# A change to a kernel

A Trainium2 kernel in Tile for eight cores. Each change is traced through the code before it is run; then its result is given, and at the end why.

## The inputs

From the reference program:

~~~python
kernel_name = 'mk_decoder_postln_d1_seqx_r4_9a6dfa'
~~~

The reference program's inputs, by name, type and shape, before any split over the cores:

~~~text
x: bfloat16 [16, 256, 512]
ctx_2048: bfloat16 [16, 256, 512]
L0_attn_Wq: bfloat16 [512, 512]
L0_attn_bq: bfloat16 [512]
L0_attn_Bq: bfloat16 [16, 512]
L0_attn_Aq: bfloat16 [512, 16]
L0_attn_Wk: bfloat16 [512, 512]
L0_attn_bk: bfloat16 [512]
L0_attn_Bk: bfloat16 [16, 512]
L0_attn_Ak: bfloat16 [512, 16]
L0_attn_Wv: bfloat16 [512, 512]
L0_attn_bv: bfloat16 [512]
L0_attn_Bv: bfloat16 [16, 512]
L0_attn_Av: bfloat16 [512, 16]
L0_attn_Wo: bfloat16 [512, 512]
L0_attn_bo: bfloat16 [512]
L0_attn_Bo: bfloat16 [16, 512]
L0_attn_Ao: bfloat16 [512, 16]
L0_xattn_decay: bfloat16 [1, 16, 1]
L0_ffn_w1: bfloat16 [2048, 512]
L0_ffn_b1: bfloat16 [2048]
L0_ffn_ln_g: bfloat16 [2048]
L0_ffn_ln_b: bfloat16 [2048]
L0_ffn_w2: bfloat16 [512, 2048]
L0_ffn_b2: bfloat16 [512]
~~~

## The kernel

This version passes the check below. Lines that stand in the diff are not repeated here, as marked.

~~~python
from concourse import mybir
from concourse.masks import make_identity
CORES = ("core_a", "core_b", "hbm")
def input_shard_spec():
    return {
        "x": (CORES, None, None),
        "ctx_2048": (CORES, None, None),
        "L0_ffn_w1": (CORES, None),
        "L0_ffn_w2": (None, CORES),
    }
def kernel(tc, ins, outs):
    nc = tc.nc
    dt = mybir.dt
    BF, F32, F16 = dt.bfloat16, dt.float32, dt.float16
    A = mybir.AluOpType
    AF = mybir.ActivationFunctionType
    X = mybir.AxisListType.X
    V, S, G, T = nc.vector, nc.scalar, nc.gpsimd, nc.tensor
    EPS = 1e-5
    FMAX = 3.4028235e38
    ALL = [list(range(8))]
    out = outs[0]
    x, ctx = ins["x"], ins["ctx_2048"]
    W = {w: ins[f"L0_attn_W{w}"] for w in "qkvo"}
    bias = {w: ins[f"L0_attn_b{w}"] for w in "qkvo"}
# ... lines 26 to 415 stand in the diff
~~~

## The check

Each version is built for the chip and then run in the instruction-level simulator with its race detector on. The run must end, and the outputs must be finite and agree with the reference within bounds. A version can fail by a data race, a semaphore race, a deadlock, NaN or inf, wrong values, a read of memory that it has not written, or a refusal by the build. The simulator fills memory that was never written with NaN and refuses most reads of bytes that still belong to an earlier tile. Tile gives a tile its slot at its first write; tiles of one tag take their slots in the order in which the code first writes them, while other ready work may be reordered; a deadlock over slots is found when the kernel is built.

## Change 1, to the kernel above

~~~diff
--- before.py
+++ after.py
@@ -26,390 +26,469 @@
     LB = {w: ins[f"L0_attn_B{w}"] for w in "qkvo"}
     LA = {w: ins[f"L0_attn_A{w}"] for w in "qkvo"}
     import contextlib
+    def run(*gens):
+        live = [[g, n, 0] for g, n in gens]
+        while live:
+            live.sort(key=lambda e: e[2])
+            e = live[0]
+            try:
+                next(e[0])
+                e[2] += 1.0 / e[1]
+            except StopIteration:
+                live.remove(e)
     with contextlib.ExitStack() as es:
         sb = es.enter_context(tc.sbuf_pool(name="sb", bufs=1))
         wk = es.enter_context(tc.sbuf_pool(name="wk", bufs=2))
         st = es.enter_context(tc.sbuf_pool(name="st", bufs=4))
         ps = es.enter_context(tc.psum_pool(name="ps", bufs=1))
         es.enter_context(nc.allow_low_precision(reason="bf16 tiles"))
-        def big(dtype=F32, shape=(128, 1024)):
-            return ps.tile(list(shape), dtype, tag="big", bufs=3, name="big")
-        def sm(dtype=F32, shape=(128, 512)):
-            return ps.tile(list(shape), dtype, tag="sm", bufs=2, name="sm")
-        w1n = sb.tile([128, 2, 512], BF, name="w1n")
-        nc.sync.dma_start(out=w1n[:], in_=ins["L0_ffn_w1"][:].rearrange("(t p) d -> p t d", p=128))
-        w2n = sb.tile([128, 4, 256], BF, name="w2n")
-        nc.scalar.dma_start(out=w2n[:], in_=ins["L0_ffn_w2"][:].rearrange("(t p) d -> p t d", p=128))
-        xn = []
-        for b in range(2):
-            t_ = sb.tile([128, 2, 512], BF, name=f"xn{b}")
-            nc.sync.dma_start(out=t_[:], in_=x[b].rearrange("(t p) d -> p t d", p=128))
-            xn.append(t_)
+        def S2(shape=(128, 1024), dtype=F32):
+            return ps.tile(list(shape), dtype, tag="S", bufs=2, name="S")
+        def pt(shape=(128, 4, 128), dtype=BF):
+            return ps.tile(list(shape), dtype, tag="t", bufs=2, name="t")
+        def acc(shape=(128, 512), dtype=F32):
+            return ps.tile(list(shape), dtype, tag="acc", bufs=1, name="acc")
+        def load(eng, shape, src, name, **kw):
+            t_ = sb.tile(shape, BF, name=name, **kw)
+            eng.dma_start(out=t_[:], in_=src)
+            return t_
+        xn, cn, Wn = [None, None], [None, None], {}
+        Q1, Q2 = nc.sync, nc.gpsimd
+        tok = lambda v: v.rearrange("(t p) d -> p t d", p=128)
+        xn[0] = load(Q1, [128, 2, 512], tok(x[0]), "xn0")
         Bt = sb.tile([128, 512], BF, name="Bt")
-        At = sb.tile([128, 4, 4, 32], BF, name="At")
-        G.memset(At[:], 0.0)
         Ar = sb.tile([128, 4, 4, 16], BF, name="Ar")
-        Wn = {}
         for i, w in enumerate("qkvo"):
-            nc.scalar.dma_start(out=Bt[32 * i:32 * i + 16, :], in_=LB[w][:, :])
-            nc.scalar.dma_start(out=Ar[:, i], in_=LA[w][:].rearrange("(p t) r -> p t r", t=4))
+            S.dma_start(out=Ar[:, i], in_=LA[w][:].rearrange("(p t) r -> p t r", t=4))
+        Wn["q"] = load(Q1, [128, 4, 512], tok(W["q"][:]), "Wnq", tag="wnhs", bufs=4)
         for i, w in enumerate("qkvo"):
-            Wn[w] = sb.tile([128, 4, 512], BF, tag="wnhs", bufs=4, name=f"Wn{w}")
-            (nc.sync if i % 2 == 0 else nc.scalar).dma_start(out=Wn[w][:], in_=W[w][:].rearrange("(t p) d -> p t d", p=128))
+            S.dma_start(out=Bt[32 * i:32 * i + 16, :], in_=LB[w][:, :])
+        Wn["k"] = load(Q1, [128, 4, 512], tok(W["k"][:]), "Wnk", tag="wnhs", bufs=4)
+        w1n = load(Q1, [128, 2, 512], tok(ins["L0_ffn_w1"][:]), "w1n")
+        w2n = load(Q1, [128, 4, 256], tok(ins["L0_ffn_w2"][:]), "w2n")
+        bq1 = load(S, [1, 512], bias["q"][:].partition_broadcast(1), "bq1")
+        Wn["v"] = load(Q1, [128, 4, 512], tok(W["v"][:]), "Wnv", tag="wnhs", bufs=4)
+        xn[1] = load(Q1, [128, 2, 512], tok(x[1]), "xn1")
         rows = sb.tile([8, 128], BF, name="rows")
         dec = sb.tile([4, 4], BF, name="dec")
-        nc.sync.dma_start(out=dec[:], in_=ins["L0_xattn_decay"][0].rearrange("(c g) u -> c (g u)", g=4))
-        nc.sync.dma_start(out=rows[4:8, :], in_=bias["q"][:].rearrange("(t p) -> t p", p=128))
-        cn = []
+        Q1.dma_start(out=dec[:], in_=ins["L0_xattn_decay"][0].rearrange("(c g) u -> c (g u)", g=4))
+        Q1.dma_start(out=rows[4:8, :], in_=bias["v"][:].rearrange("(t p) -> t p", p=128))
+        Wn["o"] = load(Q1, [128, 4, 512], tok(W["o"][:]), "Wno", tag="wnhs", bufs=4)
         for b in range(2):
-            t_ = sb.tile([128, 2, 512], BF, name=f"cn{b}")
-            nc.sync.dma_start(out=t_[:], in_=ctx[b].rearrange("(t p) d -> p t d", p=128))
-            cn.append(t_)
-        bvb = sb.tile([128, 512], BF, name="bvb")
-        nc.scalar.dma_start(out=bvb[:], in_=bias["v"][:].partition_broadcast(128))
-        bo1 = sb.tile([1, 512], BF, name="bo1")
-        nc.scalar.dma_start(out=bo1[:], in_=bias["o"][:].partition_broadcast(1))
-        b1r = sb.tile([2, 2048], BF, name="b1r")
-        nc.scalar.dma_start(out=b1r[:], in_=ins["L0_ffn_b1"][:].partition_broadcast(2))
-        b2b = sb.tile([128, 512], BF, name="b2b")
-        nc.scalar.dma_start(out=b2b[:], in_=ins["L0_ffn_b2"][:].partition_broadcast(128))
-        gb = sb.tile([128, 2048], BF, name="gb")
-        nc.sync.dma_start(out=gb[:], in_=ins["L0_ffn_ln_g"][:].partition_broadcast(128))
-        bb = sb.tile([128, 2048], BF, name="bb")
-        nc.sync.dma_start(out=bb[:], in_=ins["L0_ffn_ln_b"][:].partition_broadcast(128))
+            cn[b] = load(Q1, [128, 2, 512], tok(ctx[b]), f"cn{b}")
+        bo1 = load(Q1, [1, 512], bias["o"][:].partition_broadcast(1), "bo1")
+        b1r = load(Q1, [1, 2048], ins["L0_ffn_b1"][:].partition_broadcast(1), "b1r")
+        b2b = load(Q1, [128, 512], ins["L0_ffn_b2"][:].partition_broadcast(128), "b2b")
+        gb = load(Q1, [128, 2048], ins["L0_ffn_ln_g"][:].partition_broadcast(128), "gb")
+        bb = load(Q1, [128, 2048], ins["L0_ffn_ln_b"][:].partition_broadcast(128), "bb")
         idb = sb.tile([128, 128], BF, name="idb")
         make_identity(nc, idb[:])
         idh = sb.tile([128, 128], F16, name="idh")
         V.tensor_copy(out=idh[:], in_=idb[:])
+        At = sb.tile([128, 4, 4, 32], BF, name="At")
+        V.memset(At[:], 0.0)
         ones = sb.tile([128, 128], F32, name="ones")
         V.memset(ones[:], 1.0)
-        onesb = sb.tile([1, 128], BF, name="onesb")
+        onesb = sb.tile([1, 256], BF, name="onesb")
         V.memset(onesb[:], 1.0)
-        ex = sb.tile([128, 4], F32, name="ex")
-        V.memset(ex[:], -0.5)
+        ex = sb.tile([128, 2], F32, name="ex")
+        V.memset(ex[:, 0:1], -0.5)
+        V.memset(ex[:, 1:2], 0.5)
+        c1536 = sb.tile([128, 1], F32, name="c1536")
+        V.memset(c1536[:], 1536.0)
         sel4 = sb.tile([128, 4], BF, name="sel4")
         V.tensor_reduce(out=sel4[:], in_=idb[:].rearrange("p (g c) -> p c g", c=32)[:, 0:4, :], axis=X, op=A.add)
         sel = sb.tile([128, 4, 128], BF, name="sel")
         V.tensor_copy(out=sel[:], in_=sel4[:].unsqueeze(2).to_broadcast([128, 4, 128]))
-        c1536 = sb.tile([128, 1], F32, name="c1536")
-        V.memset(c1536[:], 1536.0)
-        asum = sb.tile([128, 2], F32, name="asum")
-        V.tensor_reduce(out=asum[:, 0:1], in_=w1n[:].rearrange("p a b -> p (a b)"), axis=X, op=A.add, apply_absolute_value=True)
-        V.tensor_reduce(out=asum[:, 1:2], in_=w2n[:].rearrange("p a b -> p (a b)"), axis=X, op=A.add, apply_absolute_value=True)
-        p_ = sm()
-        T.matmul(p_[0:1, 0:2], lhsT=ones[:, 0:1], rhs=asum[:], start=True, stop=True)
-        mysum = sb.tile([1, 2], F32, name="mysum")
-        V.tensor_copy(out=mysum[:], in_=p_[0:1, 0:2])
-        allsum = sb.tile([1, 8, 2], F32, name="allsum")
-        with tc.collective(replica_groups=ALL, shared_outs=[allsum[:]], sems=1) as cc:
-            (s0,) = cc.sems
-            inc = cc.remote_dma_broadcast_einops(allsum[:], mysum[:], remote_sem=s0, repeat="R p f -> S p R f")
-            cc.wait_inc(s0, 16, acquire=[allsum[:]])
-        p_ = sm()
-        T.matmul(p_[:, 0:16], lhsT=ones[0:1, :], rhs=allsum[:].rearrange("p r f -> p (r f)"), start=True, stop=True)
-        mw = sb.tile([128, 2], F32, name="mw")
-        V.tensor_reduce(out=mw[:], in_=p_[:, 0:16].rearrange("p (r f) -> p f r", f=2), axis=X, op=A.add)
-        V.tensor_scalar(out=mw[:], in0=mw[:], scalar1=1.0 / (2048 * 512), scalar2=1e-5, op0=A.mult, op1=A.max)
-        thr = sb.tile([128, 2], F32, name="thr")
-        V.tensor_scalar(out=thr[:], in0=mw[:], scalar1=0.5, scalar2=None, op0=A.mult)
-        nthr = sb.tile([128, 2], F32, name="nthr")
-        V.tensor_scalar(out=nthr[:], in0=mw[:], scalar1=-0.5, scalar2=None, op0=A.mult)
-        mw127 = sb.tile([128, 2], F32, name="mw127")
-        V.tensor_scalar(out=mw127[:], in0=mw[:], scalar1=1.0 / 127.0, scalar2=None, op0=A.mult)
-        snd = wk.tile([128, 2048], BF, tag="h", name="snd")
-        for i, wn in enumerate((w1n, w2n)):
-            wf = wn[:].rearrange("p a b -> p (a b)")
-            neg = wk.tile([128, 1024], BF, tag="u", name="neg")
-            V.tensor_scalar(out=neg[:], in0=wf, scalar1=nthr[:, i:i + 1], scalar2=None, op0=A.is_lt)
-            ter = wk.tile([128, 1024], BF, tag="x2f", name="ter")
-            V.scalar_tensor_tensor(out=ter[:], in0=wf, scalar=thr[:, i:i + 1], in1=neg[:], op0=A.is_gt, op1=A.subtract)
-            pb = sm(BF, (128, 1024))
-            for a in range(4 if i == 0 else 2):
-                for c in range(2 if i == 0 else 4):
-                    src = ter[:, c * 512 + a * 128:c * 512 + a * 128 + 128] if i == 0 else ter[:, c * 256 + a * 128:c * 256 + a * 128 + 128]
-                    o_ = (a * 256 + c * 128) if i == 0 else (a * 512 + c * 128)
-                    T.transpose(pb[:, o_:o_ + 128], src, idb[:])
-            V.tensor_copy(out=snd[:, i * 1024:(i + 1) * 1024], in_=pb[:])
-        wg = sb.tile([128, 8, 2048], BF, name="wg")
-        with tc.collective(replica_groups=ALL, shared_outs=[wg[:]], sems=1) as cc:
-            (s0,) = cc.sems
-            cc.remote_dma_broadcast_einops(wg[:], snd[:], remote_sem=s0, repeat="R p f -> S p R f")
-            cc.wait_inc(s0, 16, acquire=[wg[:]])
-        for i in range(4):
-            G.tensor_copy(out=At[:, :, i, 0:16], in_=Ar[:, i])
-        ATt = sb.tile([128, 512], BF, name="ATt")
-        pb = sm(BF, (128, 4, 128))
-        for t_ in range(4):
-            T.transpose(pb[:, t_], At[:, t_].rearrange("p w r -> p (w r)"), idb[:])
-        V.tensor_scalar(out=ATt[:].rearrange("q (p t) -> q t p", t=4), in0=pb[:], scalar1=0.5, scalar2=None, op0=A.mult)
-        V.tensor_copy(out=rows[0:4, :].rearrange("c (g r) -> c g r", r=32), in_=dec[:].unsqueeze(2).to_broadcast([4, 4, 32]))
-        pb = sm(BF, (128, 8))
-        T.transpose(pb[:], rows[:], idb[0:8, 0:8])
-        cols = sb.tile([128, 8], F32, name="cols")
-        V.tensor_copy(out=cols[:], in_=pb[:])
-        xT = []
-        for b in range(2):
-            t_ = sb.tile([128, 4, 256], BF, name=f"xT{b}")
-            for q in range(2):
-                pb = sm(BF, (128, 4, 128))
-                for c in range(4):
-                    T.transpose(pb[:, c], xn[b][:, q, c * 128:(c + 1) * 128], idb[:])
-                V.tensor_copy(out=t_[:, :, q * 128:(q + 1) * 128], in_=pb[:])
-            xT.append(t_)
-        WT = {}
-        for i, w in enumerate("qkvo"):
-            WT[w] = sb.tile([128, 4, 512], F16, name=f"WT{w}")
-            for d2 in range(2):
-                pw = big(F32, (128, 2, 512))
-                for k in range(2):
-                    d = 2 * d2 + k
-                    for o in range(4):
-                        T.matmul(pw[:, k, o * 128:(o + 1) * 128], lhsT=Wn[w][:, o, d * 128:(d + 1) * 128], rhs=idb[:], start=(o == 0), stop=False, skip_group_check=True)
-                    T.matmul(pw[:, k], lhsT=Bt[32 * i:32 * i + 16, d * 128:(d + 1) * 128], rhs=ATt[32 * i:32 * i + 16, :], start=False, stop=True, skip_group_check=True)
-                if d2 == 0:
-                    S.copy(out=WT[w][:, 0:2], in_=pw[:])
-                else:
-                    V.tensor_copy(out=WT[w][:, 2:4], in_=pw[:])
-        rp = []
-        for b in range(2):
-            sqT = wk.tile([128, 4, 256], F32, tag="h", name="sqT")
-            for q in range(2):
-                pb = sm(BF, (128, 4, 128))
-                for c in range(4):
-                    T.transpose(pb[:, c], cn[b][:, q, c * 128:(c + 1) * 128], idb[:])
-                S.activation(out=sqT[:, :, q * 128:(q + 1) * 128], in_=pb[:], func=AF.Square, scale=2.0 ** -10)
-            rT = wk.tile([128, 4, 256], BF, tag="oT", name="rT")
-            for c in range(4):
-                V.tensor_tensor_scan(out=rT[:, c], data0=cols[:, c:c + 1].to_broadcast([128, 256]), data1=sqT[:, c], initial=0.0, op0=A.mult, op1=A.add)
-            for q in range(2):
-                pb = sm(BF, (128, 4, 128))
-                for c in range(4):
-                    T.transpose(pb[:, c], rT[:, c, q * 128:(q + 1) * 128], idb[:])
-                r_ = sb.tile([128, 512], BF, name=f"rp{b}{q}")
-                V.tensor_scalar(out=r_[:], in0=pb[:].rearrange("p a b -> p (a b)"), scalar1=2.0 ** -20, scalar2=2.0 ** 50, op0=A.add, op1=A.min)
-                rp.append(r_)
         mts, vas = [], []
         for b in range(2):
             mt = sb.tile([128, 2, 4, 32], BF, name=f"mt{b}")
             G.memset(mt[:], 0.0)
             mts.append(mt)
-            for q in range(2):
-                va = sb.tile([128, 16, 33], BF, name=f"va{b}{q}")
-                G.memset(va[:, :, 32:33], 1.0)
-                vas.append(va)
-        def attention(b):
-            qk = {}
-            for wi, w in enumerate("qk"):
-                qk[w] = sb.tile([128, 4, 256], F16, name=f"{w}T{b}")
-                for h2 in range(2):
-                    pq = sm(F32, (128, 2, 256))
+            va = sb.tile([128, 2, 16, 33], BF, name=f"va{b}")
+            G.memset(va[:, :, :, 32:33], 1.0)
+            vas.append(va)
+        xT, WT, rp = [None, None], {}, [None] * 4
+        qk = {}
+        WG = {}
+        def xpose(b):
+            t_ = sb.tile([128, 4, 256], BF, name=f"xT{b}")
+            xT[b] = t_
+            for q in range(2):
+                pb = pt()
+                for c in range(4):
+                    T.transpose(pb[:, c], xn[b][:, q, c * 128:(c + 1) * 128], idb[:])
+                V.tensor_copy(out=t_[:, :, q * 128:(q + 1) * 128], in_=pb[:])
+                yield
+        ATt = sb.tile([128, 512], BF, name="ATt")
+        def lora_a():
+            for i in range(4):
+                V.tensor_copy(out=At[:, :, i, 0:16], in_=Ar[:, i])
+            pb = pt()
+            for t_ in range(4):
+                T.transpose(pb[:, t_], At[:, t_].rearrange("p w r -> p (w r)"), idb[:])
+            V.tensor_scalar(out=ATt[:].rearrange("q (p t) -> q t p", t=4), in0=pb[:], scalar1=0.5, scalar2=None, op0=A.mult)
+            yield
+        def wprep(w):
+            i = "qkvo".index(w)
+            WT[w] = sb.tile([128, 4, 512], F16, name=f"WT{w}")
+            for d2 in range(2):
+                pw_ = S2((128, 2, 512))
+                for k in range(2):
+                    d = 2 * d2 + k
+                    for o in range(4):
+                        T.matmul(pw_[:, k, o * 128:(o + 1) * 128], lhsT=Wn[w][:, o, d * 128:(d + 1) * 128], rhs=idb[:], start=(o == 0), stop=False, skip_group_check=True)
+                    T.matmul(pw_[:, k], lhsT=Bt[32 * i:32 * i + 16, d * 128:(d + 1) * 128], rhs=ATt[32 * i:32 * i + 16, :], start=False, stop=True, skip_group_check=True)
+                if d2 == 0 or w == "o":
+                    S.copy(out=WT[w][:, 2 * d2:2 * d2 + 2], in_=pw_[:])
+                else:
+                    V.tensor_copy(out=WT[w][:, 2:4], in_=pw_[:])
+                yield
+        def proj(b):
+            for w in "qk":
+                t_ = sb.tile([128, 4, 256], F16, name=f"{w}T{b}")
+                qk[w, b] = t_
+                p = S2((128, 4, 256))
+                for o in range(4):
+                    for d in range(4):
+                        T.matmul(p[:, o], lhsT=WT[w][:, d, o * 128:(o + 1) * 128], rhs=xT[b][:, d], start=(d == 0), stop=(d == 3 and w == "k"))
+                    if w == "q":
+                        T.matmul(p[:, o], lhsT=bq1[:, o * 128:(o + 1) * 128], rhs=onesb[:], start=False, stop=True)
+                S.copy(out=t_[:], in_=p[:])
+                yield
+        def projv(b):
+            p = S2((128, 2, 512))
+            for q in range(2):
+                for d in range(4):
+                    T.matmul(p[:, q], lhsT=xT[b][:, d, q * 128:(q + 1) * 128], rhs=WT["v"][:, d], start=(d == 0), stop=(d == 3))
+            S.copy(out=vas[b][:, :, :, 0:32], in_=p[:].rearrange("p t (h e) -> p t h e", e=32))
+            yield
+        def absum():
+            asum = sb.tile([128, 2], F32, name="asum")
+            jk = wk.tile([128, 1024], BF, name="u")
+            for i, wn in enumerate((w1n, w2n)):
+                S.activation(out=jk[:], in_=wn[:].rearrange("p a b -> p (a b)"), func=AF.Abs, accum_out=asum[:, i:i + 1])
+            p_ = pt((1, 2), F32)
+            T.matmul(p_[:], lhsT=ones[:, 0:1], rhs=asum[:], start=True, stop=True)
+            mysum = sb.tile([1, 2], F32, name="mysum")
+            V.tensor_copy(out=mysum[:], in_=p_[:])
+            allsum = sb.tile([1, 8, 2], F32, name="allsum")
+            with tc.collective(replica_groups=ALL, shared_outs=[allsum[:]], sems=1) as cc:
+                (s0,) = cc.sems
+                cc.remote_dma_broadcast_einops(allsum[:], mysum[:], remote_sem=s0, repeat="R p f -> S p R f")
+                cc.wait_inc(s0, 16, acquire=[allsum[:]])
+            WG["sum"] = allsum
+            yield
+        def ternary():
+            p_ = pt((128, 16), F32)
+            T.matmul(p_[:], lhsT=ones[0:1, :], rhs=WG["sum"][:].rearrange("p r f -> p (r f)"), start=True, stop=True)
+            mw = sb.tile([128, 2], F32, name="mw")
+            V.tensor_reduce(out=mw[:], in_=p_[:].rearrange("p (r f) -> p f r", f=2), axis=X, op=A.add)
+            V.tensor_scalar(out=mw[:], in0=mw[:], scalar1=1.0 / (2048 * 512), scalar2=1e-5, op0=A.mult, op1=A.max)
+            thr = sb.tile([128, 2], F32, name="thr")
+            V.tensor_scalar(out=thr[:], in0=mw[:], scalar1=0.5, scalar2=None, op0=A.mult)
+            nthr = sb.tile([128, 2], F32, name="nthr")
+            V.tensor_scalar(out=nthr[:], in0=mw[:], scalar1=-0.5, scalar2=None, op0=A.mult)
+            mw127 = sb.tile([128, 2], F32, name="mw127")
+            V.tensor_scalar(out=mw127[:], in0=mw[:], scalar1=1.0 / 127.0, scalar2=None, op0=A.mult)
+            imw = sb.tile([128, 2], F32, name="imw")
+            V.reciprocal(out=imw[:], in_=mw127[:])
+            WG["mw127"], WG["imw"] = mw127, imw
+            snd = wk.tile([128, 2048], BF, tag="h", name="snd")
+            for i, wn in enumerate((w1n, w2n)):
+                wf = wn[:].rearrange("p a b -> p (a b)")
+                neg = wk.tile([128, 1024], BF, tag="u", name="neg")
+                G.tensor_scalar(out=neg[:], in0=wf, scalar1=nthr[:, i:i + 1], scalar2=None, op0=A.is_lt)
+                ter = wk.tile([128, 1024], BF, tag="x2f", name="ter")
+                V.scalar_tensor_tensor(out=ter[:], in0=wf, scalar=thr[:, i:i + 1], in1=neg[:], op0=A.is_gt, op1=A.subtract)
+                pb = pt((128, 1024))
+                for a in range(4 if i == 0 else 2):
+                    for c in range(2 if i == 0 else 4):
+                        src = ter[:, c * 512 + a * 128:c * 512 + a * 128 + 128] if i == 0 else ter[:, c * 256 + a * 128:c * 256 + a * 128 + 128]
+                        o_ = (a * 256 + c * 128) if i == 0 else (a * 512 + c * 128)
+                        T.transpose(pb[:, o_:o_ + 128], src, idb[:])
+                V.tensor_copy(out=snd[:, i * 1024:(i + 1) * 1024], in_=pb[:])
+                yield
+            wg = sb.tile([128, 8, 2048], BF, name="wg")
+            with tc.collective(replica_groups=ALL, shared_outs=[wg[:]], sems=1) as cc:
+                (s0,) = cc.sems
+                cc.remote_dma_broadcast_einops(wg[:], snd[:], remote_sem=s0, repeat="R p f -> S p R f")
+                cc.wait_inc(s0, 16, acquire=[wg[:]])
+            WG["wg"] = wg
+            yield
+        cols = sb.tile([128, 8], F32, name="cols")
+        def decay_cols():
+            V.tensor_copy(out=rows[0:4, :].rearrange("c (g r) -> c g r", r=32), in_=dec[:].unsqueeze(2).to_broadcast([4, 4, 32]))
+            pb = pt((128, 8))
+            T.transpose(pb[:], rows[:], idb[0:8, 0:8])
+            V.tensor_copy(out=cols[:], in_=pb[:])
+            yield
+        beff = sb.tile([1, 512], F16, name="beff")
+        def bias_row():
+            bvc = sb.tile([128, 4], F16, name="bvc")
+            V.tensor_copy(out=bvc[:], in_=cols[:, 4:8])
+            p = acc((1, 512))
+            for d in range(4):
+                T.matmul(p[:], lhsT=bvc[:, d:d + 1], rhs=WT["o"][:, d], start=(d == 0), stop=False)
+            T.matmul(p[:], lhsT=onesb[:, 0:1], rhs=bo1[:], start=False, stop=True)
+            S.copy(out=beff[:], in_=p[:])
+            yield
+        def recur(b):
+            sqT = wk.tile([128, 4, 256], F32, tag="h", name="sqT")
+            for q in range(2):
+                pb = pt()
+                for c in range(4):
+                    T.transpose(pb[:, c], cn[b][:, q, c * 128:(c + 1) * 128], idb[:])
+                S.activation(out=sqT[:, :, q * 128:(q + 1) * 128], in_=pb[:], func=AF.Square, scale=2.0 ** -10)
+                yield
+            rT = wk.tile([128, 4, 256], BF, tag="y", name="rT")
+            for c in range(4):
+                V.tensor_tensor_scan(out=rT[:, c], data0=cols[:, c:c + 1].to_broadcast([128, 256]), data1=sqT[:, c], initial=0.0, op0=A.mult, op1=A.add)
+                if c % 2:
+                    yield
+            for q in range(2):
+                pb = pt()
+                for c in range(4):
+                    T.transpose(pb[:, c], rT[:, c, q * 128:(q + 1) * 128], idb[:])
+                r_ = sb.tile([128, 512], BF, name=f"rp{b}{q}")
+                V.tensor_scalar(out=r_[:], in0=pb[:].rearrange("p a b -> p (a b)"), scalar1=2.0 ** -20, scalar2=2.0 ** 50, op0=A.add, op1=A.min)
+                rp[2 * b + q] = r_
+                yield
+        mTs, ats = [None, None], {}
+        def pass1(b):
+            qT, kT, mt = qk["q", b], qk["k", b], mts[b]
+            for c in range(4):
+                for g2 in range(2):
+                    p1 = S2((128, 2, 2, 256))
+                    for q in range(2):
+                        for gi in range(2):
+                            g = g2 * 2 + gi
+                            T.matmul(p1[:, gi, q], lhsT=qT[32 * g:32 * g + 32, c, q * 128:(q + 1) * 128], rhs=kT[32 * g:32 * g + 32, c], start=True, stop=True)
+                    V.tensor_reduce(out=mt[:, :, 2 * g2:2 * g2 + 2, c], in_=p1[:].rearrange("p g q k -> p q g k"), axis=X, op=A.max)
+                    yield
+            mT = sb.tile([128, 256], BF, name=f"mT{b}")
+            pb = pt((128, 256))
+            for q in range(2):
+                T.transpose(pb[:, q * 128:(q + 1) * 128], mt[:, q].rearrange("p g c -> p (g c)"), idb[:])
+            V.tensor_scalar(out=mT[:], in0=pb[:], scalar1=-1.0, scalar2=None, op0=A.mult)
+            mTs[b] = mT
+            yield
+        def pass2(b):
+            qT, kT, mT = qk["q", b], qk["k", b], mTs[b]
+            at = sb.tile([128, 2, 512], BF, name=f"at{b}")
+            ats[b] = at
+            for c in range(4):
+                po = ps.tile([128, 2, 4, 33], F32, tag="po", name="po")
+                for g2 in range(2):
+                    p2 = S2((128, 2, 2, 256))
                     for k in range(2):
-                        o = h2 * 2 + k
-                        for d in range(4):
-                            T.matmul(pq[:, k], lhsT=WT[w][:, d, o * 128:(o + 1) * 128], rhs=xT[b][:, d], start=(d == 0), stop=(d == 3))
-                    if w == "q":
-                        for k in range(2):
-                            o = h2 * 2 + k
-                            S.activation(out=qk[w][:, o], in_=pq[:, k], func=AF.Identity, bias=cols[:, 4 + o:5 + o])
-                    else:
-                        S.copy(out=qk[w][:, h2 * 2:h2 * 2 + 2], in_=pq[:])
-            for q in range(2):
-                pv = sm()
-                for d in range(4):
-                    T.matmul(pv[:], lhsT=xT[b][:, d, q * 128:(q + 1) * 128], rhs=WT["v"][:, d], start=(d == 0), stop=(d == 3))
-                V.tensor_tensor(out=vas[2 * b + q][:, :, 0:32], in0=pv[:].rearrange("p (h e) -> p h e", e=32), in1=bvb[:].rearrange("p (h e) -> p h e", e=32), op=A.add)
-            qT, kT = qk["q"], qk["k"]
-            mt = mts[b]
-            for c in range(4):
-                for g2 in range(2):
-                    p1 = big(F32, (128, 2, 2, 256))
+                        for gi in range(2):
+                            g = g2 * 2 + gi
+                            T.matmul(p2[:, gi, k], lhsT=kT[32 * g:32 * g + 32, c, k * 128:(k + 1) * 128], rhs=qT[32 * g:32 * g + 32, c], start=True, stop=False)
+                        for gi in range(2):
+                            g = g2 * 2 + gi
+                            T.matmul(p2[:, gi, k], lhsT=sel[32 * g:32 * g + 32, c], rhs=mT[32 * g:32 * g + 32, :], start=False, stop=True)
+                    PT = wk.tile([128, 2, 2, 256], BF, name="PT", bufs=4)
+                    S.activation(out=PT[:], in_=p2[:], func=AF.Exp, scale=32.0 ** -0.5)
                     for gi in range(2):
                         g = g2 * 2 + gi
                         for q in range(2):
-                            T.matmul(p1[:, gi, q], lhsT=qT[32 * g:32 * g + 32, c, q * 128:(q + 1) * 128], rhs=kT[32 * g:32 * g + 32, c], start=True, stop=True)
-                    V.tensor_reduce(out=mt[:, :, 2 * g2:2 * g2 + 2, c], in_=p1[:].rearrange("p g q k -> p q g k"), axis=X, op=A.max)
-            mT = sb.tile([128, 256], BF, name=f"mT{b}")
-            pb = sm(BF, (128, 256))
-            for q in range(2):
-                T.transpose(pb[:, q * 128:(q + 1) * 128], mt[:, q].rearrange("p g c -> p (g c)"), idb[:])
-            V.tensor_scalar(out=mT[:], in0=pb[:], scalar1=-1.0, scalar2=None, op0=A.mult)
-            ats = [sb.tile([128, 512], BF, name=f"at{b}{q}") for q in range(2)]
-            for half in range(2):
-                po = [sm(F32, (128, 8, 33)) for q in range(2)]
-                for ch in range(2):
-                    c = half * 2 + ch
-                    for g2 in range(2):
-                        p2 = big(F32, (128, 2, 2, 256))
-                        for gi in range(2):
-                            g = g2 * 2 + gi
                             for k in range(2):
-                                T.matmul(p2[:, gi, k], lhsT=kT[32 * g:32 * g + 32, c, k * 128:(k + 1) * 128], rhs=qT[32 * g:32 * g + 32, c], start=True, stop=False)
-                                T.matmul(p2[:, gi, k], lhsT=sel[32 * g:32 * g + 32, c], rhs=mT[32 * g:32 * g + 32, :], start=False, stop=True)
-                        PT = wk.tile([128, 2, 2, 256], BF, name="PT", bufs=4)
-                        S.activation(out=PT[:], in_=p2[:], func=AF.Exp, scale=32.0 ** -0.5)
-                        for gi in range(2):
-                            g = g2 * 2 + gi
-                            for q in range(2):
-                                for k in range(2):
-                                    T.matmul(po[q][:, ch * 4 + g], lhsT=PT[:, gi, k, q * 128:(q + 1) * 128], rhs=vas[2 * b + k][:, 4 * c + g], start=(k == 0), stop=(k == 1))
-                for q in range(2):
-                    rz = st.tile([128, 8], F32, name="rz")
-                    V.reciprocal(out=rz[:], in_=po[q][:, :, 32])
-                    V.tensor_tensor(out=ats[q][:, half * 256:(half + 1) * 256].rearrange("p (h e) -> p h e", e=32), in0=po[q][:, :, 0:32], in1=rz[:].unsqueeze(2).to_broadcast([128, 8, 32]), op=A.mult)
-            return ats
-        def pw(o_, i_, n=1):
-            G.tensor_tensor(out=o_, in0=i_, in1=ex[:, 0:n], op=A.pow)
-        def entry(b, q, at):
+                                T.matmul(po[:, q, g], lhsT=PT[:, gi, k, q * 128:(q + 1) * 128], rhs=vas[b][:, k, 4 * c + g], start=(k == 0), stop=(k == 1))
+                    yield
+                rz = st.tile([128, 2, 4], F32, name="rz")
+                V.reciprocal(out=rz[:], in_=po[:, :, :, 32])
+                V.tensor_tensor(out=at[:, :, c * 128:(c + 1) * 128].rearrange("p q (h e) -> p q h e", e=32), in0=po[:, :, :, 0:32], in1=rz[:].unsqueeze(3).to_broadcast([128, 2, 4, 32]), op=A.mult)
+                yield
+        def pw(o_, i_, e_=0, n=1):
+            G.tensor_tensor(out=o_, in0=i_, in1=ex[:, e_:e_ + n], op=A.pow)
+        ents, hss = {}, {}
+        def tiny(name, n=1):
+            return st.tile([128, n], F32, name=name)
+        def entry(b, q):
             t = 2 * b + q
-            pb = sm(BF, (128, 4, 128))
-            for c in range(4):
-                T.transpose(pb[:, c], at[:, c * 128:(c + 1) * 128], idb[:])
+            at = ats[b]
+            pb = pt()
+            for c in range(4):
+                T.transpose(pb[:, c], at[:, q, c * 128:(c + 1) * 128], idb[:])
             oT = wk.tile([128, 4, 128], BF, name="oT")
             V.tensor_copy(out=oT[:], in_=pb[:])
-            p1 = sm()
+            yield
+            p1 = acc()
             for c in range(4):
                 T.matmul(p1[:], lhsT=oT[:, c], rhs=WT["o"][:, c], start=(c == 0), stop=False)
             T.matmul(p1[:], lhsT=idb[:], rhs=xn[b][:, q], start=False, stop=False)
-            T.matmul(p1[:], lhsT=onesb[:], rhs=bo1[:], start=False, stop=True)
+            T.matmul(p1[:], lhsT=onesb[:, 0:128], rhs=beff[:], start=False, stop=True)
             s6 = st.tile([128, 6], F32, name="s6a")
             V.bn_stats(out=s6[:], in_=p1[:])
-            mv1 = st.tile([128, 2], F32, name="mv1")
+            mv1 = tiny("mv1", 2)
             V.bn_aggr(out=mv1[:], in_=s6[:])
             u = wk.tile([128, 512], F32, name="u")
             V.scalar_tensor_tensor(out=u[:], in0=p1[:], scalar=mv1[:, 0:1], in1=rp[t][:], op0=A.subtract, op1=A.mult)
+            yield
             s6b = st.tile([128, 6], F32, name="s6b")
             V.bn_stats(out=s6b[:], in_=u[:])
-            mv2 = st.tile([128, 2], F32, name="mv2")
+            mv2 = tiny("mv2", 2)
             V.bn_aggr(out=mv2[:], in_=s6b[:])
-            e1 = st.tile([128, 1], F32, name="e1")
+            e1 = tiny("e1")
             V.tensor_scalar(out=e1[:], in0=mv1[:, 1:2], scalar1=EPS, scalar2=2.0 ** -40, op0=A.add, op1=A.mult)
-            e2 = st.tile([128, 1], F32, name="e2")
+            e2 = tiny("e2")
             V.tensor_scalar(out=e2[:], in0=e1[:], scalar1=EPS, scalar2=mv2[:, 1:2], op0=A.mult, op1=A.add)
-            k2 = st.tile([128, 1], F32, name="k2")
+            k2 = tiny("k2")
             pw(k2[:], e2[:])
-            ok = st.tile([128, 1], F32, name="ok")
+            ok = tiny("ok")
             V.tensor_scalar(out=ok[:], in0=e1[:], scalar1=FMAX / 512, scalar2=mv2[:, 1:2], op0=A.mult, op1=A.is_gt)
             V.tensor_tensor(out=k2[:], in0=k2[:], in1=ok[:], op=A.mult)
-            x2 = sb.tile([128, 512], BF, name=f"x2_{t}")
+            yield
             x2f = wk.tile([128, 512], F32, name="x2f")
             V.tensor_scalar(out=x2f[:], in0=u[:], scalar1=mv2[:, 0:1], scalar2=k2[:], op0=A.subtract, op1=A.mult)
-            V.tensor_tensor(out=x2[:], in0=x2f[:], in1=b2b[:], op=A.add)
-            m2 = st.tile([128, 1], F32, name="m2")
+            m2 = tiny("m2")
             V.tensor_reduce(out=m2[:], in_=x2f[:], axis=X, op=A.max, apply_absolute_value=True)
-            ms = st.tile([128, 1], F32, name="ms")
+            ms = tiny("ms")
             V.tensor_tensor(out=ms[:], in0=k2[:], in1=k2[:], op=A.mult)
             V.tensor_scalar(out=ms[:], in0=ms[:], scalar1=mv2[:, 1:2], scalar2=EPS, op0=A.mult, op1=A.add)
-            r1 = st.tile([128, 1], F32, name="r1")
+            r1 = tiny("r1")
             pw(r1[:], ms[:])
-            tt = st.tile([128, 1], F32, name="tt")
+            yield
+            tt = tiny("tt")
             V.tensor_scalar(out=tt[:], in0=m2[:], scalar1=r1[:], scalar2=1e-5, op0=A.mult, op1=A.max)
-            rt = st.tile([128, 1], F32, name="rt")
+            rt = tiny("rt")
             V.reciprocal(out=rt[:], in_=tt[:])
-            sc = st.tile([128, 1], F32, name="sc")
+            sc = tiny("sc")
             V.tensor_scalar(out=sc[:], in0=rt[:], scalar1=r1[:], scalar2=127.0, op0=A.mult, op1=A.mult)
-            al = st.tile([128, 1], F32, name="al")
-            V.tensor_scalar(out=al[:], in0=tt[:], scalar1=mw127[:, 0:1], scalar2=None, op0=A.mult)
-            ia = st.tile([128, 1], F32, name="ia")
-            V.reciprocal(out=ia[:], in_=al[:])
-            hl = st.tile([128, 2], BF, name="hl")
-            V.tensor_copy(out=hl[:, 0:1], in_=ia[:])
-            V.tensor_tensor(out=hl[:, 1:2], in0=ia[:], in1=hl[:, 0:1], op=A.subtract)
-            ph = sm(BF, (2, 128))
-            T.transpose(ph[:], hl[:], idb[:])
-            hlT = st.tile([2, 128], BF, name="hlT")
-            V.tensor_copy(out=hlT[:], in_=ph[:])
             qh = wk.tile([128, 512], F16, name="qh")
             S.activation(out=qh[:], in_=x2f[:], func=AF.Identity, bias=c1536[:], scale=sc[:])
-            pq = sm(F16, (128, 4, 128))
+            x2 = sb.tile([128, 512], BF, name=f"x2_{t}")
+            G.tensor_tensor(out=x2[:], in0=x2f[:], in1=b2b[:], op=A.add)
+            al = tiny("al")
+            V.tensor_scalar(out=al[:], in0=tt[:], scalar1=WG["mw127"][:, 0:1], scalar2=None, op0=A.mult)
+            ia = st.tile([128, 1], BF, name="ia")
+            V.tensor_scalar(out=ia[:], in0=rt[:], scalar1=WG["imw"][:, 0:1], scalar2=None, op0=A.mult)
+            yield
+            ph = pt((1, 128))
+            T.transpose(ph[:], ia[:], idb[:])
+            iaT = st.tile([1, 128], BF, name="iaT", bufs=2)
+            V.tensor_copy(out=iaT[:], in_=ph[:])
+            pq = pt(dtype=F16)
             for c in range(4):
                 T.transpose(pq[:, c], qh[:, c * 128:(c + 1) * 128], idh[:])
             qT = wk.tile([128, 4, 128], BF, name="q1T")
             V.tensor_scalar(out=qT[:], in0=pq[:], scalar1=-1536.0, scalar2=None, op0=A.add)
-            return x2, al, hlT, qT
-        def mm1(t, al, hlT, qT):
+            ents[t] = (x2, al, iaT, qT)
+            yield
+        def mm1(t):
+            x2, al, iaT, qT = ents[t]
+            wg = WG["wg"]
             hs = sb.tile([128, 2048], BF, tag="wnhs", bufs=4, name=f"hs{t}")
+            hss[t] = hs
             for cc in range(2):
-                p = big(F32, (128, 2, 512))
+                p = S2((128, 2, 512))
                 for ci in range(2):
                     c = 2 * cc + ci
                     for d in range(4):
                         T.matmul(p[:, ci], lhsT=qT[:, d], rhs=wg[:, 2 * c:2 * c + 2, d * 256:(d + 1) * 256], start=(d == 0), stop=False)
-                    T.matmul(p[:, ci], lhsT=hlT[:], rhs=b1r[:, c * 512:(c + 1) * 512], start=False, stop=True)
+                    T.matmul(p[:, ci], lhsT=iaT[:], rhs=b1r[:, c * 512:(c + 1) * 512], start=False, stop=True)
                 S.activation(out=hs[:, cc * 1024:(cc + 1) * 1024], in_=p[:].rearrange("p a b -> p (a b)"), func=AF.Silu, scale=al[:])
-            return hs
-        def mid(t, hs, x2, mine):
+                yield
+        hh = {}
+        def gelu(t):
             h = wk.tile([128, 2048], BF, name="h")
-            sh = st.tile([128, 1], F32, name="sh")
-            S.activation(out=h[:], in_=hs[:], func=AF.Gelu, accum_out=sh[:])
+            sh = tiny("sh")
+            S.activation(out=h[:], in_=hss[t][:], func=AF.Gelu, accum_out=sh[:])
+            hh[t] = (h, sh)
+            yield
+        def mid(t, mine):
+            x2 = ents[t][0]
+            wg = WG["wg"]
+            h, sh = hh[t]
             junk = wk.tile([128, 2048], BF, tag="q3", name="junk")
-            sh2 = st.tile([128, 1], F32, name="sh2")
+            sh2 = tiny("sh2")
             S.activation(out=junk[:], in_=h[:], func=AF.Square, accum_out=sh2[:])
-            mu = st.tile([128, 1], F32, name="mu")
+            mu = tiny("mu")
             V.tensor_scalar(out=mu[:], in0=sh[:], scalar1=1.0 / 2048, scalar2=None, op0=A.mult)
-            mu2 = st.tile([128, 1], F32, name="mu2")
+            mu2 = tiny("mu2")
             V.tensor_tensor(out=mu2[:], in0=mu[:], in1=mu[:], op=A.mult)
-            va = st.tile([128, 1], F32, name="va")
+            va = tiny("va")
             V.scalar_tensor_tensor(out=va[:], in0=sh2[:], scalar=1.0 / 2048, in1=mu2[:], op0=A.mult, op1=A.subtract)
             V.tensor_scalar(out=va[:], in0=va[:], scalar1=0.0, scalar2=EPS, op0=A.max, op1=A.add)
-            rs = st.tile([128, 1], F32, name="rs")
+            rs = tiny("rs")
             pw(rs[:], va[:])
+            yield
             y = wk.tile([128, 2048], BF, name="y")
             V.tensor_scalar(out=y[:], in0=h[:], scalar1=mu[:], scalar2=rs[:], op0=A.subtract, op1=A.mult)
+            yield
             V.tensor_tensor(out=y[:], in0=y[:], in1=gb[:], op=A.mult)
+            yield
             V.tensor_tensor(out=y[:], in0=y[:], in1=bb[:], op=A.add)
-            m3 = st.tile([128, 1], F32, name="m3")
-            V.tensor_reduce(out=m3[:], in_=y[:], axis=X, op=A.max, apply_absolute_value=True)
-            sy = st.tile([128, 1], F32, name="sy")
-            S.activation(out=junk[:], in_=y[:], func=AF.Square, accum_out=sy[:])
-            V.tensor_scalar(out=sy[:], in0=sy[:], scalar1=1.0 / 2048, scalar2=EPS, op0=A.mult, op1=A.add)
-            r3 = st.tile([128, 1], F32, name="r3")
-            pw(r3[:], sy[:])
-            t3 = st.tile([128, 1], F32, name="t3")
-            V.tensor_scalar(out=t3[:], in0=m3[:], scalar1=r3[:], scalar2=1e-5, op0=A.mult, op1=A.max)
-            rt3 = st.tile([128, 1], F32, name="rt3")
+            yield
+            y2 = wk.tile([128, 2048], F32, name="y2", bufs=1)
+            sm = tiny("sm", 2)
+            S.activation(out=y2[:], in_=y[:], func=AF.Square, accum_out=sm[:, 0:1])
+            junk = wk.tile([128, 2048], BF, tag="q3", name="junk2")
+            V.tensor_scalar(out=junk[:], in0=y2[:], scalar1=1.0, scalar2=0.0, op0=A.mult, op1=A.max, accum_out=sm[:, 1:2])
+            V.tensor_scalar(out=sm[:, 0:1], in0=sm[:, 0:1], scalar1=1.0 / 2048, scalar2=EPS, op0=A.mult, op1=A.add)
+            rm = tiny("rm", 2)
+            pw(rm[:], sm[:], 0, 2)
+            yield
+            t3 = tiny("t3")
+            V.tensor_scalar(out=t3[:], in0=rm[:, 1:2], scalar1=rm[:, 0:1], scalar2=1e-5, op0=A.mult, op1=A.max)
+            rt3 = tiny("rt3")
             V.reciprocal(out=rt3[:], in_=t3[:])
-            f3 = st.tile([128, 1], F32, name="f3")
-            V.tensor_scalar(out=f3[:], in0=rt3[:], scalar1=r3[:], scalar2=127.0, op0=A.mult, op1=A.mult)
-            be = st.tile([128, 1], F32, name="be")
-            V.tensor_scalar(out=be[:], in0=t3[:], scalar1=mw127[:, 1:2], scalar2=None, op0=A.mult)
+            f3 = tiny("f3")
+            V.tensor_scalar(out=f3[:], in0=rt3[:], scalar1=rm[:, 0:1], scalar2=127.0, op0=A.mult, op1=A.mult)
             q3 = wk.tile([128, 2048], F16, name="q3")
             V.tensor_scalar(out=q3[:], in0=y[:], scalar1=f3[:], scalar2=1536.0, op0=A.mult, op1=A.add)
+            be = tiny("be")
+            V.tensor_scalar(out=be[:], in0=t3[:], scalar1=WG["mw127"][:, 1:2], scalar2=None, op0=A.mult)
+            yield
             qT = wk.tile([128, 16, 128], BF, tag="h", name="q3T")
             for c8 in range(2):
-                pq = sm(F16, (128, 8, 128))
+                pq = pt((128, 8, 128), F16)
                 for c in range(8):
                     T.transpose(pq[:, c], q3[:, (c8 * 8 + c) * 128:(c8 * 8 + c + 1) * 128], idh[:])
                 V.tensor_scalar(out=qT[:, c8 * 8:c8 * 8 + 8], in0=pq[:], scalar1=-1536.0, scalar2=None, op0=A.add)
-            p4 = sm()
+                yield
+            p4 = acc()
             for i in range(16):
                 r, j = i // 2, i % 2
                 T.matmul(p4[:], lhsT=qT[:, i], rhs=wg[:, r, 1024 + j * 512:1536 + j * 512], start=(i == 0), stop=(i == 15))
-            s4 = wk.tile([128, 512], F32, name="s4")
+            s4 = wk.tile([128, 512], F32, tag="x2f", name="s4")
             V.scalar_tensor_tensor(out=s4[:], in0=p4[:], scalar=be[:], in1=x2[:], op0=A.mult, op1=A.add)
             s6 = st.tile([128, 6], F32, name="s6c")
             V.bn_stats(out=s6[:], in_=s4[:])
-            mv = st.tile([128, 2], F32, name="mv4")
+            mv = tiny("mv4", 2)
             V.bn_aggr(out=mv[:], in_=s6[:])
-            e4 = st.tile([128, 1], F32, name="e4")
+            e4 = tiny("e4")
             V.tensor_scalar(out=e4[:], in0=mv[:, 1:2], scalar1=EPS, scalar2=None, op0=A.add)
-            k4 = st.tile([128, 1], F32, name="k4")
+            k4 = tiny("k4")
             pw(k4[:], e4[:])
+            yield
             V.tensor_scalar(out=mine, in0=s4[:], scalar1=mv[:, 0:1], scalar2=k4[:], op0=A.subtract, op1=A.mult)
-        ents = []
-        for b in range(2):
-            ats = attention(b)
-            ents += [entry(b, q, ats[q]) for q in range(2)]
-        hss = [mm1(t, *ents[t][1:]) for t in range(4)]
-        for b in range(2):
-            mine = sb.tile([128, 2, 512], BF, name=f"mine{b}")
-            for q in range(2):
-                t = 2 * b + q
-                mid(t, hss[t], ents[t][0], mine[:, q])
+            yield
+        mines = [sb.tile([128, 2, 512], BF, name=f"mine{b}") for b in range(2)]
+        def send(b):
             every = sb.tile([128, 8, 2, 512], BF, tag="every", name=f"every{b}")
             with tc.collective(replica_groups=ALL, shared_outs=[every[:]], sems=1) as cc:
                 (s0,) = cc.sems
-                cc.remote_dma_broadcast_einops(every[:], mine[:], remote_sem=s0, repeat="R p q f -> S p R q f")
+                cc.remote_dma_broadcast_einops(every[:], mines[b][:], remote_sem=s0, repeat="R p q f -> S p R q f")
                 cc.wait_inc(s0, 16, acquire=[every[:]])
             for q in range(2):
                 o_ = out[:, q * 128:(q + 1) * 128, :].rearrange("(r b) p d -> b p r d", b=2)[b]
                 nc.sync.dma_start(out=o_, in_=every[:, :, q, :])
+            yield
+        def seq(*gs):
+            for g in gs:
+                yield from g
+        run((seq(xpose(0), lora_a(), wprep("q"), wprep("k"), proj(0)), 1))
+        run((absum(), 1))
+        run((pass1(0), 1), (seq(wprep("v"), projv(0)), 0.6))
+        run((seq(ternary(), xpose(1), proj(1), projv(1)), 1))
+        run((pass2(0), 1), (pass1(1), 1), (seq(decay_cols(), wprep("o"), bias_row(), recur(0)), 0.8))
+        run((pass2(1), 1), (seq(entry(0, 0), entry(0, 1)), 1), (recur(1), 0.5))
+        run((seq(mm1(0), mm1(1)), 0.5), (seq(entry(1, 0), entry(1, 1)), 1))
+        run((seq(gelu(0), gelu(1)), 1))
+        run((seq(mm1(2), mm1(3)), 0.5), (mid(0, mines[0][:, 0]), 1), (mid(1, mines[0][:, 1]), 1))
+        run((seq(gelu(2), gelu(3)), 1))
+        run((send(0), 1))
+        run((mid(2, mines[1][:, 0]), 1), (mid(3, mines[1][:, 1]), 1))
+        run((send(1), 1))
~~~

### Trace

1. The hunk, part by part.
   - Helpers: `run` interleaves generators. PSUM tags become S (2 bufs), t (2), acc (1) and po (1).
   - Loads are reordered. `bq1` is new, `bvb` is gone, and `b1r` shrinks to one row.
   - Constants: `ex` holds -0.5 and 0.5, `onesb` is 256 wide, and `va` merges both q.
   - Projections: q takes its bias by matmul, and v's bias moves into `beff`.
   - `absum`/`ternary`: the sum uses Abs with `accum_out`, `neg` is on GpSimd, and `imw` is new.
   - `pass2` uses one `po` per c. `entry` keeps a single bf16 `ia`. `mid` takes its max from `y2` and `pw` over two columns.
   - Schedule: the `run(...)` calls at the end.

2. PSUM. `S2` tiles are 4096 B, so 2 × 2 banks = 4. The largest `pt` tile is `(128, 1024)` bf16 at 2048 B, giving 2 banks. acc is 1 bank. po is 2·4·33·4 = 1056 B, 1 bank. The total is 8, exactly full, and no tile needs more.

3. SBUF looks near the limit, so it is summed in bytes with 32-byte padding.
   - sb: xn 4096, Bt 1024, Ar 512, wnhs 16384, w1n and w2n 4096, bq1 1024, rows and dec 288, cn 4096, bo1 1024, b1r 4096, b2b 1024, gb and bb 8192, idb and idh 512, At 1024, ones and onesb 1024. Running sum 48416.
   - ex, c1536 and sel4 96, sel 1024, mt 1024, va 4224, xT 4096, WT 16384, qT/kT 8192, ATt 1024, small sums 288, wg 32768, cols and bvc 64, beff 1024, rp 4096, mT 1024, at 4096, x2 4096, mines 4096, every 16384. sb totals 152416.
   - wk: u 4096, h 8192, x2f 4096, y 8192, q3 8192, y2 8192, PT 8192, oT, qh and q1T 6144. Total 55296.
   - st: 33 tags × 4 × 32 = 4224, plus iaT 2 × 256 = 512. Total 4736.
   - The sum is 212448. The Trainium skill's SBUF page gives 224 − 16 ≈ 208 KiB, which is 212992. It fits by a few hundred bytes, provided nothing unseen takes space. The earlier version sums to 209824 the same way; 64-byte padding would have put that version over, so 32 is consistent.

4. Does any name get read before its generator sets it? `qk[.,0]` comes from run 1 and `pass1(0)` is run 3. `mTs[0]` is set at the end of run 3 and `pass2(0)` is run 5. `proj(1)` is in run 4 and `pass1(1)` in run 5. `rp[0..1]` comes from run 5 and `entry(0,*)` is run 6. `rp[2..3]` and `ats[1]` come from run 6 and `entry(1,*)` is run 7. `cols` precedes `bias_row` and `recur(0)` inside one `seq`. `WG["sum"]` is set in run 2 and `wg` in run 4. Every read follows its write.

5. Do rotating slots deadlock? `iaT` and `q1T` have two bufs and are read by `mm1`. In run 7, `mm1(0)` runs its two steps at clock 0 and 2, while `entry(1,0)` writes its third `iaT` in its sixth section, at clock 5. `mm1(1)` steps at 4 and 6, and `entry(1,1)` writes the fourth at 11. The readers precede.

   Tag h: snd, sqT0, sqT1, h0, h1, then `q3T`. In `mid`, section 2 (`y`) is h's last reader and the `q3T` write is section 7. h2 then needs a q3T gone, and its reader p4 is in section 9 of the previous run. This closes.

   Tag q3: junk and junk2 have no reader, so they are freed after their write. The two `q3` tiles of mids 0 and 1 fill both slots and go by section 8. Tag y holds y0 and y1 together, two slots. Tag x2f holds s4 of both mids, two slots. `y2` with `bufs=1` is written and read within one section.

   `po` spans yields with one slot, but `pass2(0)` and `pass2(1)` stand in different `run` calls. S, t and acc tiles never span a yield. hs0..3 take the four slots that Wnq..Wno leave, all read by run 5.

6. Accumulation groups. In `pass2` two groups are now open at once: `p2[:, 0, k]` and `p2[:, 1, k]`. The gi stride is 2·256·4 = 2048 B, so they lie in different banks, and the first k's groups are closed before k=1 clears bits. The row tiles at 32g also write different banks, which the PSUM page's row-tile warning asks for. `pass1` with q outside and gi inside has the same placement.

   In `proj`, o=0 and o=1 share a bank, but each closes before the next opens: q closes with the `bq1` matmul `stop=True`, k at d=3. In `po`, each (q,g) runs k=0 and k=1 back to back, so a later clear touches only finished columns, whose data stays.

7. Bias algebra. q: `bq1[:, o*128:...]` as lhsT with ones gives bq[o·128+m] in every column, as the Identity bias did. v: softmax weights sum to one through `rz`, so the bias adds bv to `at`, whose feature order is c·128+g·32+e, the natural one. `rows[4:8]` now loads v, so `cols[:, 4+d]` is chunk d, matching `WT["o"][:, d]`. `beff` adds bo once. The mixed bf16 and fp16 operands match existing pairs such as oT with `WT["o"]`.

8. `ia`: rt·imw = 1/(tt·mw127), the inverse of `al`. Dropping the low half leaves at most about 2^-8 relative error on the b1 term only. That is a loss of accuracy, small beside the int8-style quantisation that follows. The transpose writes 128 contiguous bf16 values into one row, an even count.

9. The `mid` maximum: `op1=A.max, accum_out=sm[:, 1:2]` must reduce with max for `rm[:, 1]` to be max|y|. `ex[:, 0:2]` gives (ms)^-0.5 and (max y²)^0.5, and `t3`, `f3` use columns 1 and 0 in the right places. An accumulator that summed would give a t3 far too large. The Trainium skill says such an accumulator exists but not which op reduces; the scalar 0.0 is harmless to squares either as operand or as seed. No printed line contradicts the max reading.

10. Remaining legality. `G.tensor_scalar` and the x2 add touch SBUF only. The `at` multiply has three free dims (2,4,32), within the three 3-D patterns of `tensor_tensor`. Abs accumulates in fp32 into separate columns. `every` still has one slot, and `send(1)` follows `send(0)` as its two collectives did before. The `va` ones column and columns 0:32 cover all 33.

11. Weighing. No ordering, slot or bank fault was found. The narrowest points are the few hundred bytes of SBUF left and the max accumulator of step 9. The riskiest new access is `iaT`/`q1T` on two slots, closed by `mm1(0)` finishing at clock 2 before the write at clock 5. The forecast is that the version passes.

Verdict before the run: it passes the check (chance of passing: 80 in 100).

### Result

The version passed the check.

## Why change 1 passed

A near version deadlocked:

~~~text
concourse.bass_interp.DeadlockException: Deadlock detected!
Tile acc_1440 (needed by I-1483, InstMatmult from kernel.py::454) is waiting for a slot of tag 'acc' (without tag= or offset=, a tile's tag is its name) of pool 'ps' (bufs=1); all of that tag's slots are held by acc_1452.
Tile h_1552 (needed by I-1554, InstActivation from kernel.py::397) is waiting for a slot of tag 'h' (without tag= or offset=, a tile's tag is its name) of pool 'wk' (bufs=2); all of that tag's slots are held by h_1549, q3T_1439.
If the tiles on a line above must be live at the same time, raise bufs= for their tag or give some of them another tag.
[cut]
~~~

From that version to this one:

~~~diff
--- before.py
+++ after.py
@@ -443,5 +443,4 @@
             yield
             qT = wk.tile([128, 16, 128], BF, tag="h", name="q3T")
-            p4 = acc()
             for c8 in range(2):
                 pq = pt((128, 8, 128), F16)
@@ -450,8 +449,8 @@
                 V.tensor_scalar(out=qT[:, c8 * 8:c8 * 8 + 8], in0=pq[:], scalar1=-1536.0, scalar2=None, op0=A.add)
                 yield
-                for i in range(8 * c8, 8 * c8 + 8):
-                    r, j = i // 2, i % 2
-                    T.matmul(p4[:], lhsT=qT[:, i], rhs=wg[:, r, 1024 + j * 512:1536 + j * 512], start=(i == 0), stop=(i == 15))
-                yield
+            p4 = acc()
+            for i in range(16):
+                r, j = i // 2, i % 2
+                T.matmul(p4[:], lhsT=qT[:, i], rhs=wg[:, r, 1024 + j * 512:1536 + j * 512], start=(i == 0), stop=(i == 15))
             s4 = wk.tile([128, 512], F32, tag="x2f", name="s4")
             V.scalar_tensor_tensor(out=s4[:], in0=p4[:], scalar=be[:], in1=x2[:], op0=A.mult, op1=A.add)
~~~

The weakest place is the single `acc` slot shared by `mid(0)` and `mid(1)`, which `run` interleaves. The order inside a clock flips: `live.sort` is stable and each entry stays where its step left it. Sections 7, 9 and 11 start with `mid(0)`, sections 8 and 10 with `mid(1)`.

In the near version `p4 = acc()` was created in section 7 (`acc_1440` for `mid(0)`, `acc_1452` for `mid(1)`) but first written in section 8, so `mid(1)` took the slot. I-1483, a matmul into `acc_1440`, then waited for it, as the message says.

The slot is freed only when `mid(1)`'s `V.scalar_tensor_tensor(out=s4[:], in0=p4[:], ...)` has read it. That line sits in section 11, where `mid(0)` comes first, and tiles of tag `x2f` are first written in code order. So `mid(1)`'s `s4` waits for `mid(0)`'s, which needs `acc_1440`. This last link is likely: the printed part names no `x2f`. It fits `h_1549` holding an h slot beside `q3T_1439`, with `mid(1)`'s q3T gone.

The passing version puts `p4 = acc()`, all 16 matmuls and the `s4` read in one section with no `yield` between, so one `mid` finishes with the slot before the other writes it.

The deciding rule is the first-write order of a tag, stated with the check.

On a chip. No chip run of this version is shown, and a pass in the simulator leaves that open.

The trace in hindsight. Step 5 decided it: "S, t and acc tiles never span a yield" is exactly what the near version broke. The recount gives 212448 B of SBUF and 209824 B for the earlier version, 33 small `st` tags, 8 PSUM banks, and `iaT` written at clocks 5 and 11 after `mm1` steps 0, 2 and 4, 6.

Step 9 rested on a guess, that `accum_out` reduces with `op1=A.max`; the agreeing outputs support it in the simulator. The build also settles that the 212448 B of step 3 fit. Step 11 named `iaT`/`q1T` as riskiest, while the near failure lay in `acc`, which step 5 had already closed. The trace did not work out the alternating order of the two generators.

To carry over. When generators are interleaved over a tag with one slot, check that no `yield` stands between a tile's first write and its last read, and work out which generator steps first in each section, since a stable sort can swap them.
